# A change to a kernel

A Trainium2 kernel in raw Bass. Each change is traced through the code before it is run; then its result is given, and at the end why.

## The inputs

From the reference program:

~~~python
kernel_name = 'mk_seq_postln_d1_jaxref_r8_516b1a'
~~~

The reference program's inputs, by name, type and shape:

~~~text
L0_attn_X: float32 [8, 512, 128]
L0_attn_W_in: float32 [644, 128]
L0_attn_conv_w: float32 [384, 4]
L0_attn_conv_b: float32 [384]
L0_attn_dt_bias: float32 [4]
L0_attn_A_log: float32 [4]
L0_attn_D: float32 [4]
L0_attn_norm_w: float32 [256]
L0_attn_W_out: float32 [128, 256]
L0_ffn_w_qkv: float32 [128, 384]
L0_ffn_w_o: float32 [128, 128]
L0_ffn_g1: float32 [128]
L0_ffn_b1: float32 [128]
L0_ffn_wg: float32 [128, 8]
L0_ffn_w1: float32 [8, 128, 512]
L0_ffn_bb1: float32 [8, 512]
L0_ffn_w2: float32 [8, 512, 128]
L0_ffn_bb2: float32 [8, 128]
L0_ffn_g2: float32 [128]
L0_ffn_b2: float32 [128]
~~~

## The kernel

This version passes the check below. Parts that the changes do not touch are left out, as marked.

~~~python
import concourse.bass as bass
from concourse import mybir
from contextlib import ExitStack
F32 = mybir.dt.float32
BF16 = mybir.dt.bfloat16
U32 = mybir.dt.uint32
ALU = mybir.AluOpType
ACT = mybir.ActivationFunctionType
AX = mybir.AxisListType
P = 128
BATCH, SEQ, D = 8, 512, 128
TILES = SEQ // P
EPS = 1e-5
DI, NS, MH, HD, TAPS = 256, 64, 4, 64, 4
# ... lines 15 to 17 left out
class Row:
    def __init__(self, it, p):
        self.it, self.p = it, p
    def __call__(self, per, k):
        return self.it * (2 * per) + (self.p * per + k)
def all_rows(eng, body):
    body(0, 0, True, False)
    with eng.Fori(0, BATCH // 2 - 1) as it:
        body(it, 1, False, False)
        body(it, 2, False, False)
    body(BATCH // 2 - 1, 1, False, True)
# ... lines 29 to 31 left out
def wait_apart(eng, sem, value, passed):
    eng.wait_ge(sem, value)
    eng.sem_inc(passed, 1)
class Chain:
    def __init__(self, eng, sem, per):
        self.eng, self.sem, self.per = eng, sem, per
    def begin(self, row):
        self.row, self.n = row, 0
# ... lines 40 to 44 left out
    def wait_apart(self, passed):
        wait_apart(self.eng, self.sem, self.row(self.per, self.n), passed)
    def end(self):
        assert self.n == self.per, (self.n, self.per)
def over_partitions(row_ap, n=P):
    return bass.AP(tensor=row_ap.tensor, offset=row_ap.offset, ap=[[0, n]] + [list(x) for x in row_ap.ap])
def mamba_layer(nc, X, W_in, conv_w, conv_b, dt_bias, A_log, Dskip, norm_w, W_out, x1_dram):
    sems = []
    with ExitStack() as ctx:
        def sb(name, shape, dt=F32):
            return ctx.enter_context(nc.sbuf_tensor(name, shape, dt))
        def sem(name):
            sems.append(nc.alloc_semaphore(name))
            return sems[-1]
# ... lines 59 to 73 left out
        after = sb("after", [P, P])
        minus_half = sb("minus_half", [P, TILES])
# ... lines 76 to 106 left out
        rstd = sb("rstd", [P, TILES])
        yT = sb("yT", [P, 2, SEQ])
        r = sb("r", [P, TILES, D])
        bst = sb("bst", [P, TILES, 6])
        mv = sb("mv", [P, TILES, 2])
        rstd2 = sb("rstd2", [P, TILES])
        x1 = [sb(f"x1o{p}", [P, TILES, D]) for p in range(2)]
        ps = ctx.enter_context(nc.psum_tensor("psA", [P, 8, 512], F32))
# ... lines 115 to 131 left out
        y_ready, ss_ready, rstd_ready = sem("y_ready"), sem("ss_ready"), sem("rstd_ready")
        yT_ps, yT_sb, o_ps = sem("yT_ps"), sem("yT_sb"), sem("o_ps")
        x2_ready, r_ready, var_ready, rstd2_ready, x1_ready = sem("x2_ready"), sem("r_ready"), sem("var_ready"), sem("rstd2_ready"), sem("x1_ready")
        front_own, scan_own, tail_own, act_own, pool_own = sem("front_own"), sem("scan_own"), sem("tail_own"), sem("act_own"), sem("pool_own")
        sp_passed, pool_passed, dve_passed = sem("sp_passed_a"), sem("pool_passed_a"), sem("dve_passed_a")
        block = ctx.enter_context(nc.Block())
        x_rows = X.rearrange("b (t p) d -> b p t d", p=P)
        x1_rows = x1_dram.rearrange("b (t p) d -> b p t d", p=P)
# ... lines 140 to 174 left out
            def body(it, p, first, load, last):
                row, before = Row(it, p), Row(it, p - 1)
                if load:
                    sp.wait_ge(xT_ps, row(1, 1))
                    sp.wait_ge(x2_ready, row(1, 1))
                    sp.dma_start(xin[p % 2][:, :, :], x_rows[it * 2 + p + 2]).then_inc(x_in[p % 2], 16)
                if not first:
                    sp.wait_ge(x1_ready, before(1, 1))
                    sp.dma_start(x1_rows[it * 2 + p - 1], x1[(p - 1) % 2][:, :, :]).then_inc(x1_used[(p - 1) % 2], 16)
                if not last:
                    move_c(it, p + 1)
# ... lines 186 to 690 left out
AH, DH = 16, 8
# ... lines 692 to 696 left out
def qkv_projection(nc, x1_dram, w_qkv, q_parts, k_parts, v_dram):
    sems = []
    with ExitStack() as ctx:
        def sb(name, shape, dt=F32):
            return ctx.enter_context(nc.sbuf_tensor(name, shape, dt))
        def pair(name, shape, dt=F32):
            return [sb(f"{name}{p}", shape, dt) for p in range(2)]
        def sem(name):
            sems.append(nc.alloc_semaphore(name))
            return sems[-1]
# ... lines 707 to 710 left out
        x1 = pair("x1_b", [P, TILES, D])
# ... lines 712 to 715 left out
        ps = ctx.enter_context(nc.psum_tensor("psB0", [P, 8, 512], F32))
        w_loaded, consts, w_ordered = sem("wqkv_loaded"), sem("qkv_constants"), sem("wqk_ordered")
        x_loaded = [sem(f"x1_loaded{p}") for p in range(2)]
        stored = [sem(f"qkv_stored{p}") for p in range(2)]
# ... lines 720 to 724 left out
        x1_rows = x1_dram.rearrange("b (t p) d -> b p t d", p=P)
        v_rows = v_dram.rearrange("b (t p) d -> b p t d", p=P)
        SCALE = {"q": DH ** -0.5, "k": 1.0}
        def load(pool, it, p):
            pool.dma_start(x1[p % 2][:, :, :], x1_rows[it * 2 + p]).then_inc(x_loaded[p % 2], 16)
        @block.sync
        def _(sp):
            def store(it, p):
                row = Row(it, p)
                for n, (name, dst) in enumerate((("q", q_parts), ("k", k_parts))):
                    sp.wait_ge(third_part, row(2, n + 1))
                    sp.dma_start(dst[it * 2 + p].rearrange("s c n -> c s n"), part[name][p][:, :, :]).then_inc(stored[p], 16)
                sp.wait_ge(v_sb, row(1, 1))
                sp.dma_start(v_rows[it * 2 + p], v[p][:, :, :]).then_inc(stored[p], 16)
# ... lines 739 to 745 left out
        def _(pool):
# ... lines 747 to 757 left out
        def _(act):
# ... lines 759 to 764 left out
            def body(it, p, first, last):
                row, q = Row(it, p), p % 2
                if not last:
                    xT_copy(it, p + 1)
                act.wait_ge(stored[q], (it + p // 2) * 48)
                for n, name in enumerate("qk"):
                    act.wait_ge(proj_ps, row(3, n + 1))
                    nc.scalar.activation(part[name][q][:, 0, :], ps[:, 4 * q + 1 + n, :], ACT.Copy,
                                         scale=SCALE[name]).then_inc(first_part, 1)
                act.wait_ge(proj_ps, row(3, 3))
                nc.scalar.activation(v[q][:, :, :].rearrange("p t n -> p (t n)"), ps[:, 4 * q + 3, :], ACT.Copy).then_inc(v_sb, 1)
                for n, name in enumerate("qk"):
                    act.wait_ge(rest_ready, row(2, n + 1))
                    nc.scalar.activation(part[name][q][:, 1, :], rest[name][q][:, :], ACT.Copy).then_inc(second_part, 1)
# ... lines 779 to 781 left out
        def _(dve):
# ... lines 783 to 798 left out
        def _(pe):
# ... lines 800 to 810 left out
            def body(it, p, first, last):
                row, q = Row(it, p), p % 2
                if not last:
                    turn(it, p + 1)
                pe.wait_ge(xT_sb, row(1, 1))
                if not (isinstance(it, int) and it * 2 + p < 2):
                    pe.wait_ge(rest_ready, Row(it, p - 2)(2, 2))
                    pe.wait_ge(v_sb, Row(it, p - 2)(1, 1))
                for n in range(2):
                    nc.tensor.matmul(ps[:, 4 * q + 1 + n, :], wqk[:, n, :, :].rearrange("p d h -> p (d h)"), xT[q][:, :],
                                     start=True, stop=True).then_inc(proj_ps, 1)
                for t in range(TILES):
                    ins = nc.tensor.matmul(ps[:, 4 * q + 3, t * P:(t + 1) * P], xT[q][:, t * P:(t + 1) * P],
                                           wqkv[:, 2 * D:3 * D], start=True, stop=True)
                ins.then_inc(proj_ps, 1)
# ... lines 826 to 858 left out
    return bass.AP(tensor=ap.tensor, offset=ap.offset, ap=[[0, n]] + [list(x) for x in ap.ap])
def attention_layer(nc, x1_dram, q_parts, k_parts, v_dram, w_o, g1, b1, h_dram):
    sems = []
    with ExitStack() as ctx:
        def sb(name, shape, dt=F32):
            return ctx.enter_context(nc.sbuf_tensor(name, shape, dt))
        def pair(name, shape, dt=F32):
            return [sb(f"{name}{p}", shape, dt) for p in range(2)]
        def sem(name):
            sems.append(nc.alloc_semaphore(name))
            return sems[-1]
# ... lines 870 to 876 left out
        minus_half = sb("minus_half_c", [P, TILES])
# ... lines 878 to 892 left out
        bst = sb("bst_c", [P, TILES, 6])
        mv = sb("mv_c", [P, TILES, 2])
        rstd = sb("rstd_c", [P, TILES])
# ... lines 896 to 898 left out
        ps = ctx.enter_context(nc.psum_tensor("psB", [P, 8, 512], F32))
        S_BANK, E_BANK, PV_BANK, MISC = 0, 2, 6, 7
        S_BANKS, FIRST_BANKS = 2, 6
        w_loaded, consts, vx_made = sem("wo_loaded"), sem("att_constants"), sem("vx_made")
# ... lines 903 to 909 left out
        r_ready, var_ready, rstd_ready, nrm_ready = sem("att_r"), sem("att_var"), sem("att_rstd"), sem("att_nrm")
        gain_done, h_ready, h_stored = sem("gain_done"), sem("att_h_ready"), sem("h_stored")
        dve_own = sem("dve_own_c")
        pool_passed, dve_passed, pe_passed = sem("pool_passed_c"), sem("dve_passed_c"), sem("pe_passed_c")
        block = ctx.enter_context(nc.Block())
        x1_rows = x1_dram.rearrange("b (t p) d -> b p t d", p=P)
        h_rows = h_dram.rearrange("b (t p) d -> b p t d", p=P)
# ... lines 917 to 920 left out
        def load_group(sp, it, p, g):
            q, src, heads = p % 2, it * 2 + p, slice(4 * g, 4 * g + 4)
# ... lines 923 to 937 left out
        def _(sp):
# ... lines 939 to 951 left out
            def body(it, p, first, loads, last):
                row = Row(it, p)
                if not first:
                    sp.wait_ge(r_ready, Row(it, p - 1)(1, 0))
                    sp.dma_start(x1r[:, :, :], x1_rows[it * 2 + p - 1]).then_inc(x1r_loaded, 16)
                if loads:
                    sp.wait_ge(vx_ready, row(1, 1))
                    load_v(sp, it, p + 2)
                for g in range(GROUPS):
                    if g == GROUPS - 1 and not last:
                        store_max(sp, it, p + 1)
                    if loads:
                        sp.wait_ge(e_ps, row(NEXP, (g + 1) * NEXP // GROUPS))
                        load_group(sp, it, p + 2, g)
# ... lines 966 to 980 left out
        def _(pool):
# ... lines 982 to 999 left out
            def gain(it, p):
                row = Row(it, p)
                pool.wait_ge(nrm_ready, row(1, 1))
                nc.gpsimd.tensor_tensor(h1[:, :, :], nrm[:, :, :], g1b[:, :].unsqueeze(1).broadcast_to([P, TILES, D]),
                                        ALU.mult).then_inc(gain_done, 1)
                pool.wait_ge(gain_done, row(1, 1))
                pool.wait_ge(h_stored, row(16, 0))
                nc.gpsimd.tensor_tensor(h[:, :, :], h1[:, :, :], b1b[:, :].unsqueeze(1).broadcast_to([P, TILES, D]),
                                        ALU.add).then_inc(h_ready, 1)
                pool.wait_ge(h_ready, row(1, 1))
                pool.dma_start(h_rows[it * 2 + p], h[:, :, :]).then_inc(h_stored, 16)
# ... lines 1011 to 1034 left out
        def _(act):
            act.sem_inc(exp_ready, 1)
            def exp_unit(row, u):
# ... lines 1038 to 1040 left out
                src = ps[:, E_BANK + 2 * (u % 2):E_BANK + 2 * (u % 2) + 2, :].rearrange("p k n -> p (k n)")
                src = src[:, 0:heads * stride].rearrange("p (h n) -> p h n", n=stride)[:, :, 0:width]
# ... lines 1043 to 1055 left out
            def body(it, p, first, last):
                row, before = Row(it, p), Row(it, p - 1)
                for what, n in SCHEDULE:
                    if what == "exp":
                        exp_unit(row, n)
                    elif what == "pv" and n % TILES == TILES - 1:
                        oT_copy(row, n // TILES)
                    elif what == "last pv" and n == STEPS - 1 and not first:
                        oT_copy(before, GROUPS - 1)
                    elif what == "last out" and not first:
                        oT2_copy(before)
            all_rows(act, body)
            end = Row(BATCH // 2 - 1, 1)
# ... lines 1069 to 1071 left out
        def _(dve):
# ... lines 1073 to 1085 left out
            def max_rows(row, it, p):
                q = p % 2
                src = ps[0:TILES * AH, MISC, 0:P]
# ... lines 1089 to 1099 left out
            def heads(row, g):
                src = ps[:, MISC, :].rearrange("p (t r n) -> p t r n", t=TILES, r=4)
# ... lines 1102 to 1107 left out
                nc.vector.tensor_tensor(otok[:, :, g * 32:(g + 1) * 32].rearrange("p t (r d) -> p t r d", r=4),
                                        src[:, :, :, 0:DH], rc[:, :, :, :].broadcast_to([P, TILES, 4, DH]),
                                        ALU.mult).then_inc(otok_ready, 1)
            def residual(row):
                dve.wait_ge(o_ps, row(1, 1))
                dve.wait_ge(x1r_loaded, row(16, 16))
                dve.wait_ge(nrm_ready, row(1, 0))
                nc.vector.tensor_tensor(r[:, :, :].rearrange("p t n -> p (t n)"), ps[:, MISC, :],
                                        x1r[:, :, :].rearrange("p t n -> p (t n)"), ALU.add).then_inc(r_ready, 1)
                dve.wait_ge(r_ready, row(1, 1))
                for t in range(TILES):
                    ins = nc.vector.bn_stats(bst[:, t, :], r[:, t, :])
                ins.then_inc(dve_own, 1)
                dve.wait_ge(rstd_ready, row(2, 0))
                wait_apart(dve, dve_own, row(1, 1), dve_passed)
                for t in range(TILES):
                    ins = nc.vector.bn_aggr(mv[:, t, :], bst[:, t, :])
                ins.then_inc(var_ready, 1)
            def normalise(row):
                dve.wait_ge(var_ready, row(1, 1))
                dve.wait_ge(rstd_ready, row(2, 2))
# ... lines 1129 to 1152 left out
            end = Row(BATCH // 2 - 1, 1)
# ... lines 1154 to 1157 left out
        def _(pe):
# ... lines 1159 to 1222 left out
            pe.wait_ge(w_loaded, 48)
            pe.wait_ge(kones_loaded, 32)
            pe.wait_ge(vx_made, 4)
            def body(it, p, first, last):
                row, before, after = Row(it, p), Row(it, p - 1), Row(it, p + 1)
                for what, n in SCHEDULE:
# ... lines 1229 to 1239 left out
                    elif what == "heads":
                        if n == 0:
                            if not first:
                                pe.wait_ge(r_ready, before(1, 1))
# ... lines 1244 to 1253 left out
            end = Row(BATCH // 2 - 1, 1)
# ... lines 1255 to 1260 left out
E, TOPK, F = 8, 2, 512
FC = F // P
TOKENS = BATCH * SEQ
ALL_TILES = TOKENS // P
REGION = TOKENS + P
SLOTS = E * REGION + P
PAY = D + 1
RESULTS = TOPK * TOKENS
NOWHERE = 1 << 20
SLOT_TILES = RESULTS // P + E
ROUTE_STEPS = 29
def route(nc, h_dram, wg, slots, gates, table, w1, w2, w1s, w2s):
    sems = []
    with ExitStack() as ctx:
        def sb(name, shape, dt=F32):
            return ctx.enter_context(nc.sbuf_tensor(name, shape, dt))
        def pair(name, shape, dt=F32):
            return [sb(f"{name}{p}", shape, dt) for p in range(2)]
        def sem(name):
            sems.append(nc.alloc_semaphore(name))
            return sems[-1]
# ... lines 1282 to 1285 left out
        before = sb("before", [P, P])
# ... lines 1287 to 1308 left out
        ps = ctx.enter_context(nc.psum_tensor("psR", [P, 8, 512], F32))
# ... lines 1310 to 1322 left out
        w_loaded, consts = sem("wg_loaded"), sem("route_constants")
# ... lines 1324 to 1328 left out
        pool_passed, sp_passed = sem("pool_passed_r"), sem("sp_passed_r")
        block = ctx.enter_context(nc.Block())
        h_rows = h_dram.rearrange("b (t p) d -> b p t d", p=P)
        @block.sync
        def _(sp):
            sp.dma_start(wgs[:, :], wg).then_inc(w_loaded, 16)
            with sp.Fori(0, BATCH // 2) as it:
                for p in range(2):
                    wait_apart(sp, hT_ps, it * 2, sp_passed)
                    sp.wait_ge(scattered[p], it * (16 * TOPK * TILES))
                    for k in range(TOPK):
                        sp.dma_start(pay[k][p][:, :, 0:D], h_rows[it * 2 + p]).then_inc(h_loaded[p], 16)
            for e in range(E):
                sp.dma_start(w1s[:, e * F:(e + 1) * F], w1[e]).then_inc(moe_loaded, 16)
# ... lines 1343 to 1346 left out
        def _(pool):
# ... lines 1348 to 1362 left out
            nc.gpsimd.iota(filler[:, D:PAY].bitcast(U32), pattern=[[0, 1]], base=NOWHERE, channel_multiplier=0).then_inc(consts, 1)
# ... lines 1364 to 1369 left out
            with pool.Fori(0, BATCH // 2) as it:
                for p in range(2):
                    row = Row(it, p)
                    for k in range(TOPK):
                        wait_apart(pool, idx_ready, row(TOPK, k + 1), pool_passed)
# ... lines 1375 to 1379 left out
            pool.dma_start(slots[E * REGION:SLOTS, :], filler[:, :]).then_inc(filled, 16)
# ... lines 1381 to 1384 left out
            for p in range(2):
                pool.wait_ge(scattered[p], 16 * TOPK * TILES * (BATCH // 2))
            pool.wait_ge(filled, 16 * (E + 1))
        @block.scalar
        def _(act):
# ... lines 1390 to 1398 left out
        def _(dve):
# ... lines 1400 to 1403 left out
            with dve.Fori(0, BATCH // 2) as it:
                for p in range(2):
# ... lines 1406 to 1412 left out
                    tiles = bass.ds(it * (2 * TILES) + p * TILES, TILES)
                    dve.wait_ge(scattered[p], it * (16 * TOPK * TILES))
# ... lines 1415 to 1419 left out
                    src = lg
                    for k in range(TOPK):
# ... lines 1422 to 1426 left out
                        if k == 0:
                            step(nc.vector.scalar_tensor_tensor(out=lg2[:, :, :], in0=sel[p][:, 0, :, :], scalar=-3e38,
                                                                in1=lg[:, :, :], op0=ALU.mult, op1=ALU.add))
                            src = lg2
# ... lines 1431 to 1438 left out
                    for k in range(TOPK):
# ... lines 1440 to 1442 left out
                        dve.wait_ge(idx_ready, row(TOPK, k + 1))
# ... lines 1444 to 1469 left out
            step(v.tensor_tensor(cmp[:, :, :], cmp[:, :, :], upto[:, 0:E].unsqueeze(1).broadcast_to([1, J, E]), ALU.mult))
            step(v.tensor_reduce(begin[:, :, :], cmp[:, :, :], AX.X, ALU.add))
            step(v.tensor_scalar(live[:, :, :], whose[:, :, :], float(E), float(P), ALU.is_lt, ALU.mult))
            step(v.tensor_tensor(slot[:, :, 0], number[:, :], begin[:, :, 0], ALU.subtract))
            step(v.tensor_tensor(slot[:, :, :], slot[:, :, :], live[:, :, :], ALU.mult))
            step(v.scalar_tensor_tensor(out=slot[:, :, :], in0=whose[:, :, :], scalar=float(REGION), in1=slot[:, :, :],
                                        op0=ALU.mult, op1=ALU.add))
            step(v.tensor_copy(table[:, 0, :], slot[:, :, 0]))
            step(v.tensor_scalar(whose[:, :, :], whose[:, :, :], float(E - 1), None, ALU.min))
            step(v.tensor_scalar(table[:, 1, :], whose[:, :, 0], float(D + FC), None, ALU.mult))
            step(v.tensor_scalar(table[:, 2, :], whose[:, :, 0], float(F), None, ALU.mult))
        @block.tensor
        def _(pe):
            pe.wait_ge(w_loaded, 16)
            pe.wait_ge(consts, 9)
            with pe.Fori(0, BATCH // 2) as it:
                for p in range(2):
                    row = Row(it, p)
                    pe.wait_ge(h_loaded[p], it * (16 * TOPK) + 16 * TOPK)
# ... lines 1489 to 1499 left out
                    pe.wait_ge(idx_ready, it * (2 * TOPK))
                    nc.tensor.matmul(ps[:, 4 + p, 0:TILES * E], before[:, :], cnt[p][:, :, :].rearrange("p t e -> p (t e)"),
                                     start=True, stop=True)
                    nc.tensor.matmul(ps[:, 6 + p, 0:TILES * E], ones[:, :], cnt[p][:, :, :].rearrange("p t e -> p (t e)"),
# ... lines 1504 to 1509 stand in the diff
        self.it, self.p = it, p
        self.j = it * RING + p
        self.turn = it + p // RING
        self.ring, self.pair = p % RING, p % 2
    def shift(self, d):
        if isinstance(self.it, int) and not 0 <= self.j + d < SLOT_TILES:
            return None
        return Tile(self.it, self.p + d)
    def done(self, before=0):
        if isinstance(self.it, int) and self.j + 1 - before <= 0:
            return None
        return self.it * RING + (self.p + 1 - before)
def all_tiles(eng, body):
    for p in range(RING):
        body(Tile(0, p))
    with eng.Fori(1, SLOT_TILES // RING - 1) as it:
        for p in range(RING):
# ... lines 1527 to 1533 stand in the diff
            return ctx.enter_context(nc.sbuf_tensor(name, shape, dt))
        def ring(name, n, shape, dt=F32):
            return [sb(f"{name}{p}", shape, dt) for p in range(n)]
        def sem(name):
            sems.append(nc.alloc_semaphore(name))
            return sems[-1]
# ... lines 1540 to 1543 left out
        hin = ring("hin", RING, [P, PAY])
        dest = ring("dest", RING, [P, 1], U32)
        y = ring("y_e", RING, [P, D])
        w1t = ring("w1t", 2, [P, F])
# ... lines 1548 to 1557 stand in the diff
        y_ps, y_ready, dest_ready = sem("y_ps"), sem("ey_ready"), sem("dest_ready")
        pool_passed = sem("pool_passed_e")
        block = ctx.enter_context(nc.Block())
        def offset(eng, row, tile, bound):
            cell = table[0:1, row, tile.j:tile.j + 1] if isinstance(tile.j, int) else table[0:1, row, bass.ds(tile.j, 1)]
# ... lines 1563 to 1567 left out
        def _(sp):
            def load(tile):
# ... lines 1570 to 1572 left out
                sp.dma_start(hin[tile.ring][:, :], slots[bass.ds(at, P), :]).then_inc(h_loaded[tile.ring], 16)
            for p in range(2):
                load(Tile(0, p))
            sp.dma_start(b1s[:, :], bb1.rearrange("e (c p) -> (e c) p", p=P)).then_inc(w_loaded, 16)
# ... lines 1577 to 1586 stand in the diff
            pool.wait_ge(consts, 1)
            nc.gpsimd.affine_select(out=ident[:, :], in_=ones[:, :], compare_op=ALU.is_equal, fill=0.0, base=0,
                                    pattern=[[-1, P]], channel_multiplier=1).then_inc(consts, 1)
            def body(tile):
                wait_apart(pool, y_ready, tile.done(), pool_passed)
# ... lines 1592 to 1598 stand in the diff
        def _(act):
            def weights(tile):
                at = offset(act, 2, tile, (E - 1) * F)
                wait(act, up_ps, tile.done(2))
                nc.scalar.activation(w1t[tile.pair][:, :], w1s[:, bass.ds(at, F)], ACT.Copy).then_inc(w1_ready, 1)
            def turned(tile):
                act.wait_ge(hT_ps, tile.done())
                wait(act, up_ps, tile.done(2))
                nc.scalar.activation(hT[tile.pair][:, :], ps[:, HT_BANK + tile.pair, 0:P], ACT.Copy).then_inc(hT_sb, 1)
            def gelu(tile):
                act.wait_ge(pre_ready, tile.done())
                wait(act, y_ps, tile.done(2))
                nc.scalar.activation(gT[tile.pair][:, :, :], pre[tile.pair][:, :, :], ACT.Gelu_apprx_tanh).then_inc(g_ready, 1)
            act.wait_ge(w_loaded, 32)
# ... lines 1613 to 1615 left out
            def body(tile):
                gelu(tile)
                if tile.shift(2):
                    weights(tile.shift(2))
                    turned(tile.shift(2))
            all_tiles(act, body)
        @block.vector
        def _(dve):
            dve.wait_ge(w_loaded, 32)
# ... lines 1625 to 1628 left out
            def rows(tile):
                dve.wait_ge(h_loaded[tile.ring], (tile.turn + 1) * 16)
                dve.wait_ge(stored[tile.ring], tile.turn * 16)
                nc.vector.tensor_copy(dest[tile.ring][:, :], hin[tile.ring][:, D:PAY].bitcast(U32)).then_inc(dest_ready, 1)
            def bias(tile, at):
# ... lines 1634 to 1643 left out
            def body(tile):
                at = offset(dve, 1, tile, (E - 1) * BIAS)
                before = tile.shift(-1)
                bias(tile, at)
                rows(tile)
                if before:
                    result(before, offset(dve, 1, before, (E - 1) * BIAS))
# ... lines 1651 to 1654 left out
        def _(pe):
            pe.wait_ge(w_loaded, 32)
# ... lines 1657 to 1659 left out
            def turn(tile):
                pe.wait_ge(h_loaded[tile.ring], (tile.turn + 1) * 16)
                wait(pe, hT_sb, tile.done(2))
                nc.tensor.transpose(ps[:, HT_BANK + tile.pair, 0:P], hin[tile.ring][:, 0:D], ident[:, :]).then_inc(hT_ps, 1)
            def up(tile):
# ... lines 1665 to 1667 left out
                for c in range(FC):
                    ins = nc.tensor.matmul(ps[:, UP_BANK + tile.pair, c * P:(c + 1) * P], w1t[tile.pair][:, c * P:(c + 1) * P],
                                           hT[tile.pair][:, :], start=True, stop=True)
                ins.then_inc(up_ps, 1)
            def down(tile, at):
                pe.wait_ge(g_ready, tile.done())
                wait(pe, y_ready, tile.done(2))
                for c in range(FC):
                    ins = nc.tensor.matmul(ps[:, Y_BANK + tile.pair, 0:D], gT[tile.pair][:, c, :], w2s[:, bass.ds(at + c * D, D)],
# ... lines 1677 to 1681 left out
            def body(tile):
                if tile.shift(1):
                    up(tile.shift(1))
                at = offset(pe, 2, tile, (E - 1) * F)
                if tile.shift(2):
                    turn(tile.shift(2))
# ... lines 1688 to 1694 stand in the diff
            return ctx.enter_context(nc.sbuf_tensor(name, shape, dt))
        def pair(name, shape, dt=F32):
            return [sb(f"{name}{p}", shape, dt) for p in range(2)]
# ... lines 1698 to 1863 stand in the diff
    def dram(name, shape, dt=F32):
        return nc.dram_tensor(name, shape, dt, kind="Internal").ap()
    x1 = dram("x1_rows", (BATCH, SEQ, D))
    q_parts = dram("q_parts", (BATCH, PARTS, D, SEQ), BF16)
    k_parts = dram("k_parts", (BATCH, PARTS, D, SEQ), BF16)
    v = dram("v_rows", (BATCH, SEQ, D))
    h = dram("h_rows", (BATCH, SEQ, D))
    slots = dram("slots", (SLOTS, PAY))
    results = dram("results", (RESULTS, D))
# ... lines 1873 to 1884 stand in the diff
def kernel(**inputs):
    import numpy as np
    import concourse.bacc as bacc
    from concourse.bass_utils import run_bass_kernel_spmd
# ... lines 1889 to 1897 left out
    return result.results[0]["out_rows"]
~~~

## The check

Each version is built for the chip and then run in the instruction-level simulator with its race detector on. The run must end, and the outputs must be finite and agree with the reference within bounds. A version can fail by a data race, a semaphore race, a deadlock, NaN or inf, wrong values, a read of memory that it has not written, or a refusal by the build. The simulator fills memory that was never written with NaN and refuses most reads of bytes that still belong to an earlier tile.

## Change 1, to the kernel above

~~~diff
--- before.py
+++ after.py
@@ -1504,6 +1504,7 @@
                                      start=True, stop=True).then_inc(pos_ps, 1)
     end_stage(nc, sems)
 RING = 8
+KEEP_AT = 2
 BIAS = D + FC
 class Tile:
     def __init__(self, it, p):
@@ -1527,7 +1528,7 @@
             body(Tile(it, p))
     for p in range(RING):
         body(Tile(SLOT_TILES // RING - 1, p))
-def experts(nc, slots, w1s, bb1, w2s, bb2, table, results):
+def experts(nc, slots, w1s, bb1, w2s, bb2, table, results, x1_dram, h_dram, b2, x1s, h_all):
     sems = []
     with ExitStack() as ctx:
         def sb(name, shape, dt=F32):
@@ -1548,10 +1549,12 @@
         hT = ring("hT_e", 2, [P, P])
         pre = ring("pre", 2, [P, FC, P])
         gT = ring("gT", 2, [P, FC, P])
+        b2b = sb("b2b", [P, D])
         ps = ctx.enter_context(nc.psum_tensor("psE", [P, 8, 512], F32))
         HT_BANK, UP_BANK, Y_BANK = 0, 2, 4
         w_loaded, consts = sem("moe_biases"), sem("moe_constants")
         b1_ps, b1_ready = sem("b1_ps"), sem("b1_ready")
+        b2_loaded, x1_kept, h_kept, x1_shifted = sem("b2_loaded"), sem("x1_kept"), sem("h_kept"), sem("x1_shifted")
         h_loaded = [sem(f"slots_loaded{p}") for p in range(RING)]
         stored = [sem(f"results_stored{p}") for p in range(RING)]
         hT_ps, hT_sb, w1_ready, up_ps, pre_ready, g_ready = sem("ehT_ps"), sem("ehT_sb"), sem("w1_ready"), sem("up_ps"), sem("pre_ready"), sem("g_ready")
@@ -1577,10 +1580,20 @@
             sp.dma_start(biases[:, :, 0:D], over_partitions(bb2)).then_inc(w_loaded, 16)
             for p in range(2, RING - 1):
                 load(Tile(0, p))
+            sp.dma_start(b2b[:, :], over_partitions(b2)).then_inc(b2_loaded, 16)
+            x1_rows = x1_dram.rearrange("b (t p) d -> b p t d", p=P)
+            h_rows = h_dram.rearrange("b (t p) d -> b p t d", p=P)
+            def keep(it):
+                tiles = bass.ds(it * TILES, TILES)
+                sp.dma_start(x1s[:, tiles, :], x1_rows[it]).then_inc(x1_kept, 16)
+                sp.dma_start(h_all[:, tiles, :], h_rows[it]).then_inc(h_kept, 16)
             def body(tile):
                 if tile.shift(RING - 1):
                     load(tile.shift(RING - 1))
+                if tile.p == KEEP_AT and not (isinstance(tile.it, int) and tile.it >= BATCH):
+                    keep(tile.it)
             all_tiles(sp, body)
+            sp.wait_ge(h_kept, 16 * BATCH)
         @block.gpsimd
         def _(pool):
             nc.gpsimd.memset(ones[:, :], 1.0).then_inc(consts, 1)
@@ -1592,7 +1605,14 @@
                 nc.gpsimd.indirect_dma_start(out=results, out_offset=bass.IndirectOffsetOnAxis(ap=dest[tile.ring][:, 0:1], axis=0),
                                              in_=y[tile.ring][:, :], in_offset=None, bounds_check=RESULTS - 1,
                                              oob_is_err=False).then_inc(stored[tile.ring], 16)
+                if tile.p == KEEP_AT + 2 and not (isinstance(tile.it, int) and tile.it >= BATCH):
+                    tiles = bass.ds(tile.it * TILES, TILES)
+                    pool.wait_ge(x1_kept, tile.it * 16 + 16)
+                    nc.gpsimd.tensor_tensor(x1s[:, tiles, :], x1s[:, tiles, :], b2b[:, :].unsqueeze(1).broadcast_to([P, TILES, D]),
+                                            ALU.add).then_inc(x1_shifted, 1)
+            pool.wait_ge(b2_loaded, 16)
             all_tiles(pool, body)
+            pool.wait_ge(x1_shifted, BATCH)
             for q in range(RING):
                 pool.wait_ge(stored[q], 16 * (SLOT_TILES // RING))
         @block.scalar
@@ -1688,7 +1708,7 @@
                 down(tile, at)
             all_tiles(pe, body)
     end_stage(nc, sems)
-def last_norms(nc, x1_dram, h_dram, results, gates, g2, b2, out):
+def last_norms(nc, x1s, h_all, results, gates, g2, out):
     sems = []
     with ExitStack() as ctx:
         def sb(name, shape, dt=F32):
@@ -1698,166 +1718,178 @@
         def sem(name):
             sems.append(nc.alloc_semaphore(name))
             return sems[-1]
-        g2b, b2b = sb("g2b", [P, D]), sb("b2b", [P, D])
+        g2b = sb("g2b", [P, D])
         minus_half = sb("minus_half_l", [P, TILES])
-        x1, h = pair("x1_l", [P, TILES, D]), pair("h_l", [P, TILES, D])
         ys = pair("ys", [P, TOPK, TILES, D])
-        s = [pair(f"s{k}_", [P, TILES, D]) for k in range(TOPK)]
-        bst, mv, rs = [[sb(f"{n}{k}_l", sh) for k in range(2)] for n, sh in (("bst", [P, TILES, 6]), ("mv", [P, TILES, 2]), ("rs", [P, TILES]))]
-        n1, n2 = sb("n1", [P, TILES, D]), sb("n2", [P, TILES, D])
-        x1b = pair("x1b", [P, TILES, D])
-        r = sb("r_l", [P, TILES, D])
-        o = pair("o_l", [P, TILES, D])
+        s0, s1 = pair("s0_l", [P, TILES, D]), pair("s1_l", [P, TILES, D])
+        bst, mv, rs, shift = [[pair(f"{n}{k}_l", sh) for k in range(2)]
+                              for n, sh in (("bst", [P, TILES, 6]), ("mv", [P, TILES, 2]), ("rs", [P, TILES]), ("shift", [P, TILES]))]
+        n1, n2 = pair("n1", [P, TILES, D]), pair("n2", [P, TILES, D])
+        r, o = pair("r_l", [P, TILES, D]), pair("o_l", [P, TILES, D])
         loaded = [sem(f"moe_loaded{p}") for p in range(2)]
-        x1_loaded = [sem(f"x1_loaded_l{p}") for p in range(2)]
         stored = [sem(f"out_stored{p}") for p in range(2)]
         w_loaded, consts = sem("g2_loaded"), sem("last_constants")
-        sum_ready, var_ready, rstd_ready = sem("moe_sum"), [sem(f"lvar_ready{k}") for k in range(2)], [sem(f"lrstd_ready{k}") for k in range(2)]
-        stats_ready = [sem(f"lstats{k}") for k in range(2)]
-        shift = [sb(f"shift{k}_l", [P, TILES]) for k in range(2)]
-        x1b_ready = sem("x1b_ready")
+        half_sum, sum_ready = sem("moe_half_sum"), sem("moe_sum")
+        stats_ready, var_ready = [sem(f"lstats{k}") for k in range(2)], [sem(f"lvar_ready{k}") for k in range(2)]
+        eps_added, rstd_ready = [sem(f"leps{k}") for k in range(2)], [sem(f"lrstd_ready{k}") for k in range(2)]
         shift_ready = [sem(f"lshift{k}") for k in range(2)]
         n1_ready, gain_ready, r_ready, o_ready = sem("ln1_ready"), sem("lgain_ready"), sem("lr_ready"), sem("o_ready")
         pool_passed, dve_passed = sem("pool_passed_l"), sem("dve_passed_l")
         block = ctx.enter_context(nc.Block())
-        MOE_LOADS = 16 * (TOPK + 1)
-        def by_tile(x):
-            return x.rearrange("b (t p) d -> b p t d", p=P)
+        def old(it, p):
+            return not (isinstance(it, int) and it * 2 + p < 2)
+        def use(it, p):
+            return it + p // 2
         @block.sync
         def _(sp):
             res = results.rearrange("(k b t p) d -> k b p t d", k=TOPK, b=BATCH, p=P)
             def load_moe(it, p):
-                q, b = p % 2, it * 2 + p
-                sp.dma_start(h[q][:, :, :], by_tile(h_dram)[b]).then_inc(loaded[q], 16)
                 for k in range(TOPK):
-                    sp.dma_start(ys[q][:, k, :, :], res[k, b]).then_inc(loaded[q], 16)
-            def load_x1(it, p):
-                sp.dma_start(x1[p % 2][:, :, :], by_tile(x1_dram)[it * 2 + p]).then_inc(x1_loaded[p % 2], 16)
+                    sp.dma_start(ys[p % 2][:, k, :, :], res[k, it * 2 + p]).then_inc(loaded[p % 2], 16)
             def store(it, p):
                 sp.wait_ge(o_ready, Row(it, p)(1, 1))
-                sp.dma_start(by_tile(out)[it * 2 + p], o[p % 2][:, :, :]).then_inc(stored[p % 2], 16)
+                sp.dma_start(out.rearrange("b (t p) d -> b p t d", p=P)[it * 2 + p], o[p % 2][:, :, :]).then_inc(stored[p % 2], 16)
             load_moe(0, 0)
+            load_moe(0, 1)
             sp.dma_start(g2b[:, :], over_partitions(g2)).then_inc(w_loaded, 16)
-            sp.dma_start(b2b[:, :], over_partitions(b2)).then_inc(w_loaded, 16)
-            load_x1(0, 0)
-            load_moe(0, 1)
-            load_x1(0, 1)
-            with sp.Fori(0, BATCH // 2 - 1) as it:
+            def body(it, p, load, first):
+                if load:
+                    sp.wait_ge(sum_ready, Row(it, p)(1, 1))
+                    load_moe(it, p + 2)
+                if not first:
+                    store(it, p - 2)
+            body(0, 0, True, True)
+            body(0, 1, True, True)
+            with sp.Fori(1, BATCH // 2 - 1) as it:
                 for p in range(2):
-                    row = Row(it, p)
-                    sp.wait_ge(sum_ready, row(TOPK, TOPK))
-                    load_moe(it, p + 2)
-                    sp.wait_ge(x1b_ready, row(1, 1))
-                    load_x1(it, p + 2)
-                    store(it, p)
-            for p in range(2):
-                store(BATCH // 2 - 1, p)
+                    body(it, p, True, False)
+            end = BATCH // 2 - 1
+            for p in range(4):
+                body(end, p, False, False)
             for p in range(2):
                 sp.wait_ge(stored[p], 16 * (BATCH // 2))
         @block.gpsimd
         def _(pool):
             nc.gpsimd.memset(minus_half[:, :], -0.5).then_inc(consts, 1)
             pool.wait_ge(consts, 1)
-            pool.wait_ge(w_loaded, 32)
-            def rstd(row, k):
-                pool.wait_ge(o_ready if k else n1_ready, row(1, 0))
+            def rstd(it, p, k):
+                row, q = Row(it, p), p % 2
+                if old(it, p):
+                    pool.wait_ge(o_ready if k else n1_ready, Row(it, p - 2)(1, 1))
                 wait_apart(pool, var_ready[k], row(1, 1), pool_passed)
-                nc.gpsimd.tensor_scalar(rs[k][:, :], mv[k][:, :, 1], EPS, None, ALU.add).then_inc(rstd_ready[k], 1)
-                pool.wait_ge(rstd_ready[k], row(2, 1))
-                nc.gpsimd.tensor_tensor(rs[k][:, :], rs[k][:, :], minus_half[:, :], ALU.pow).then_inc(rstd_ready[k], 1)
-            def with_bias(it, p):
+                nc.gpsimd.tensor_scalar(rs[k][q][:, :], mv[k][q][:, :, 1], EPS, None, ALU.add).then_inc(eps_added[k], 1)
+                pool.wait_ge(eps_added[k], row(1, 1))
+                nc.gpsimd.tensor_tensor(rs[k][q][:, :], rs[k][q][:, :], minus_half[:, :], ALU.pow).then_inc(rstd_ready[k], 1)
+            def gain(it, p):
                 q = p % 2
-                wait_apart(pool, x1_loaded[q], (it + p // 2 + 1) * 16, pool_passed)
-                if not (isinstance(it, int) and it * 2 + p < 2):
-                    wait_apart(pool, r_ready, Row(it, p - 1)(1, 0), pool_passed)
-                nc.gpsimd.tensor_tensor(x1b[q][:, :, :], x1[q][:, :, :], b2b[:, :].unsqueeze(1).broadcast_to([P, TILES, D]),
-                                        ALU.add).then_inc(x1b_ready, 1)
-            def gain(row):
-                wait_apart(pool, r_ready, row(1, 0), pool_passed)
-                pool.wait_ge(n1_ready, row(1, 1))
-                nc.gpsimd.tensor_tensor(n2[:, :, :], n1[:, :, :], g2b[:, :].unsqueeze(1).broadcast_to([P, TILES, D]),
+                if old(it, p):
+                    wait_apart(pool, r_ready, Row(it, p - 2)(1, 1), pool_passed)
+                pool.wait_ge(n1_ready, Row(it, p)(1, 1))
+                nc.gpsimd.tensor_tensor(n2[q][:, :, :], n1[q][:, :, :], g2b[:, :].unsqueeze(1).broadcast_to([P, TILES, D]),
                                         ALU.mult).then_inc(gain_ready, 1)
             def body(it, p, first, last):
-                rstd(Row(it, p), 0)
                 if not first:
-                    rstd(Row(it, p - 1), 1)
-                with_bias(it, p)
-                gain(Row(it, p))
+                    gain(it, p - 1)
+                rstd(it, p, 0)
+                if not first:
+                    rstd(it, p - 1, 1)
+            pool.wait_ge(w_loaded, 16)
             all_rows(pool, body)
-            rstd(Row(BATCH // 2 - 1, 1), 1)
+            gain(BATCH // 2 - 1, 1)
+            rstd(BATCH // 2 - 1, 1, 1)
         @block.scalar
         def _(act):
-            def first_norm(row, q):
-                act.wait_ge(shift_ready[0], row(1, 1))
-                act.wait_ge(gain_ready, row(1, 0))
-                for t in range(TILES):
-                    ins = nc.scalar.activation(n1[:, t, :], s[TOPK - 1][q][:, t, :], ACT.Identity, bias=shift[0][:, t:t + 1],
-                                               scale=rs[0][:, t:t + 1])
+            def first_norm(it, p):
+                q = p % 2
+                act.wait_ge(shift_ready[0], Row(it, p)(1, 1))
+                if old(it, p):
+                    act.wait_ge(gain_ready, Row(it, p - 2)(1, 1))
+                for t in range(TILES):
+                    ins = nc.scalar.activation(n1[q][:, t, :], s1[q][:, t, :], ACT.Identity, bias=shift[0][q][:, t:t + 1],
+                                               scale=rs[0][q][:, t:t + 1])
                 ins.then_inc(n1_ready, 1)
-            def second_norm(row, it, p):
-                act.wait_ge(shift_ready[1], row(1, 1))
-                act.wait_ge(stored[p % 2], (it + p // 2) * 16)
-                for t in range(TILES):
-                    ins = nc.scalar.activation(o[p % 2][:, t, :], r[:, t, :], ACT.Identity, bias=shift[1][:, t:t + 1],
-                                               scale=rs[1][:, t:t + 1])
+            def second_norm(it, p):
+                q = p % 2
+                act.wait_ge(shift_ready[1], Row(it, p)(1, 1))
+                if old(it, p):
+                    act.wait_ge(stored[q], use(it, p) * 16)
+                for t in range(TILES):
+                    ins = nc.scalar.activation(o[q][:, t, :], r[q][:, t, :], ACT.Identity, bias=shift[1][q][:, t:t + 1],
+                                               scale=rs[1][q][:, t:t + 1])
                 ins.then_inc(o_ready, 1)
-            def body(it, p, first, last):
-                first_norm(Row(it, p), p % 2)
-                if not first:
-                    second_norm(Row(it, p - 1), it, p - 1)
-            all_rows(act, body)
-            second_norm(Row(BATCH // 2 - 1, 1), BATCH // 2 - 1, 1)
+            first_norm(0, 0)
+            first_norm(0, 1)
+            with act.Fori(0, BATCH // 2 - 1) as it:
+                for p in range(2):
+                    second_norm(it, p)
+                    first_norm(it, p + 2)
+            for p in range(2):
+                second_norm(BATCH // 2 - 1, p)
         @block.vector
         def _(dve):
-            def moments(row, x, k):
-                for t in range(TILES):
-                    ins = nc.vector.bn_stats(bst[k][:, t, :], x[:, t, :])
+            def moments(it, p, x, k):
+                row, q = Row(it, p), p % 2
+                for t in range(TILES):
+                    ins = nc.vector.bn_stats(bst[k][q][:, t, :], x[:, t, :])
                 ins.then_inc(stats_ready[k], 1)
                 wait_apart(dve, stats_ready[k], row(1, 1), dve_passed)
                 for t in range(TILES):
-                    ins = nc.vector.bn_aggr(mv[k][:, t, :], bst[k][:, t, :])
+                    ins = nc.vector.bn_aggr(mv[k][q][:, t, :], bst[k][q][:, t, :])
                 ins.then_inc(var_ready[k], 1)
-            def moe_sum(row, it, p):
+            def gate(it, p, k, t):
+                return gates[:, k, bass.ds(it * (2 * TILES) + (p * TILES + t), 1)]
+            def moe_half(it, p):
                 q = p % 2
-                dve.wait_ge(loaded[q], (it + p // 2 + 1) * MOE_LOADS)
-                if not (isinstance(it, int) and it * 2 + p < 2):
-                    dve.wait_ge(n1_ready, Row(it, p - 1)(1, 0))
-                src = h[q]
-                for k in range(TOPK):
-                    for t in range(TILES):
-                        ins = nc.vector.scalar_tensor_tensor(out=s[k][q][:, t, :], in0=ys[q][:, k, t, :],
-                                                             scalar=gates[:, k, bass.ds(it * (2 * TILES) + (p * TILES + t), 1)],
-                                                             in1=src[:, t, :], op0=ALU.mult, op1=ALU.add)
-                    ins.then_inc(sum_ready, 1)
-                    dve.wait_ge(sum_ready, row(TOPK, k + 1))
-                    src = s[k][q]
-                return src
-            def residual(row, q):
-                dve.wait_ge(gain_ready, row(1, 1))
-                dve.wait_ge(x1b_ready, row(1, 1))
-                dve.wait_ge(o_ready, row(1, 0))
-                nc.vector.tensor_tensor(r[:, :, :], n2[:, :, :], x1b[q][:, :, :], ALU.add).then_inc(r_ready, 1)
-                dve.wait_ge(r_ready, row(1, 1))
-                moments(row, r, 1)
-            def norm_shift(row, k):
-                dve.wait_ge(var_ready[k], row(1, 1))
-                dve.wait_ge(rstd_ready[k], row(2, 2))
-                dve.wait_ge(o_ready if k else n1_ready, row(1, 0))
-                nc.vector.scalar_tensor_tensor(out=shift[k][:, :], in0=mv[k][:, :, 0], scalar=-1.0, in1=rs[k][:, :],
+                dve.wait_ge(loaded[q], (use(it, p) + 1) * (16 * TOPK))
+                for t in range(TILES):
+                    ins = nc.vector.scalar_tensor_tensor(out=s0[q][:, t, :], in0=ys[q][:, 0, t, :], scalar=gate(it, p, 0, t),
+                                                         in1=h_all[:, bass.ds(it * (2 * TILES) + (p * TILES + t), 1), :].rearrange("p a n -> p (a n)"),
+                                                         op0=ALU.mult, op1=ALU.add)
+                ins.then_inc(half_sum, 1)
+            def moe_sum(it, p):
+                q = p % 2
+                dve.wait_ge(half_sum, Row(it, p)(1, 1))
+                if old(it, p):
+                    dve.wait_ge(n1_ready, Row(it, p - 2)(1, 1))
+                for t in range(TILES):
+                    ins = nc.vector.scalar_tensor_tensor(out=s1[q][:, t, :], in0=ys[q][:, 1, t, :], scalar=gate(it, p, 1, t),
+                                                         in1=s0[q][:, t, :], op0=ALU.mult, op1=ALU.add)
+                ins.then_inc(sum_ready, 1)
+                dve.wait_ge(sum_ready, Row(it, p)(1, 1))
+                moments(it, p, s1[q], 0)
+            def residual(it, p):
+                q = p % 2
+                dve.wait_ge(gain_ready, Row(it, p)(1, 1))
+                if old(it, p):
+                    dve.wait_ge(o_ready, Row(it, p - 2)(1, 1))
+                nc.vector.tensor_tensor(r[q][:, :, :], n2[q][:, :, :], x1s[:, bass.ds(it * (2 * TILES) + p * TILES, TILES), :],
+                                        ALU.add).then_inc(r_ready, 1)
+                dve.wait_ge(r_ready, Row(it, p)(1, 1))
+                moments(it, p, r[q], 1)
+            def norm_shift(it, p, k):
+                row, q = Row(it, p), p % 2
+                dve.wait_ge(rstd_ready[k], row(1, 1))
+                if old(it, p):
+                    dve.wait_ge(o_ready if k else n1_ready, Row(it, p - 2)(1, 1))
+                nc.vector.scalar_tensor_tensor(out=shift[k][q][:, :], in0=mv[k][q][:, :, 0], scalar=-1.0, in1=rs[k][q][:, :],
                                                op0=ALU.mult, op1=ALU.mult).then_inc(shift_ready[k], 1)
-            def body(it, p, first, last):
-                row, before = Row(it, p), Row(it, p - 1)
-                total = moe_sum(row, it, p)
-                moments(row, total, 0)
+            def body(it, p, first, second):
+                moe_half(it, p)
+                if not first and not second:
+                    norm_shift(it, p - 2, 1)
+                moe_sum(it, p)
                 if not first:
-                    residual(before, (p - 1) % 2)
-                norm_shift(row, 0)
-                if not first:
-                    norm_shift(before, 1)
-            all_rows(dve, body)
-            end = Row(BATCH // 2 - 1, 1)
+                    residual(it, p - 1)
+                norm_shift(it, p, 0)
+            body(0, 0, True, False)
+            body(0, 1, False, True)
+            with dve.Fori(1, BATCH // 2) as it:
+                for p in range(2):
+                    body(it, p, False, False)
+            end = BATCH // 2 - 1
+            norm_shift(end, 0, 1)
             residual(end, 1)
-            norm_shift(end, 1)
+            norm_shift(end, 1, 1)
     end_stage(nc, sems)
 def layer(nc, X, W_in, conv_w, conv_b, dt_bias, A_log, Dskip, norm_w, W_out,
           w_qkv, w_o, g1, b1, wg, w1, bb1, w2, bb2, g2, b2, out):
@@ -1873,12 +1905,15 @@
     mamba_layer(nc, X, W_in, conv_w, conv_b, dt_bias, A_log, Dskip, norm_w, W_out, x1)
     qkv_projection(nc, x1, w_qkv, q_parts, k_parts, v)
     attention_layer(nc, x1, q_parts, k_parts, v, w_o, g1, b1, h)
-    with nc.sbuf_tensor("gates", [P, TOPK, ALL_TILES], F32) as gates, \
-            nc.sbuf_tensor("table", [1, 3, SLOT_TILES], U32) as table:
+    with ExitStack() as kept:
+        gates = kept.enter_context(nc.sbuf_tensor("gates", [P, TOPK, ALL_TILES], F32))
+        table = kept.enter_context(nc.sbuf_tensor("table", [1, 3, SLOT_TILES], U32))
+        x1s = kept.enter_context(nc.sbuf_tensor("x1s", [P, ALL_TILES, D], F32))
+        h_all = kept.enter_context(nc.sbuf_tensor("h_all", [P, ALL_TILES, D], F32))
         with nc.sbuf_tensor("w1s", [P, E * F], F32) as w1s, nc.sbuf_tensor("w2s", [P, E * F], F32) as w2s:
             route(nc, h, wg, slots, gates, table, w1, w2, w1s, w2s)
-            experts(nc, slots, w1s, bb1, w2s, bb2, table, results)
-        last_norms(nc, x1, h, results, gates, g2, b2, out)
+            experts(nc, slots, w1s, bb1, w2s, bb2, table, results, x1, h, b2, x1s, h_all)
+        last_norms(nc, x1s, h_all, results, gates, g2, out)
 INPUTS = ["L0_attn_X", "L0_attn_W_in", "L0_attn_conv_w", "L0_attn_conv_b", "L0_attn_dt_bias", "L0_attn_A_log",
           "L0_attn_D", "L0_attn_norm_w", "L0_attn_W_out", "L0_ffn_w_qkv", "L0_ffn_w_o", "L0_ffn_g1", "L0_ffn_b1",
           "L0_ffn_wg", "L0_ffn_w1", "L0_ffn_bb1", "L0_ffn_w2", "L0_ffn_bb2", "L0_ffn_g2", "L0_ffn_b2"]
~~~

### Trace

1. Hunks in order.
 - `KEEP_AT = 2` is added.
 - `experts` takes `x1_dram, h_dram, b2, x1s, h_all`, with new buffer `b2b` and semaphores `b2_loaded`, `x1_kept`, `h_kept`, `x1_shifted`.
 - SP loads `b2b` and calls `keep(it)` once per turn.
 - Pool adds `b2b` to four tiles of `x1s` at `tile.p == 4`.
 - `last_norms` drops its x1 and h loads. It doubles `bst, mv, rs, shift, n1, n2, r` by parity and reorders all five engines.
 - `layer` allocates `x1s` and `h_all`, each [128, 32, 128] fp32.

2. Space. `x1s` and `h_all` are 32*128*4 = 16,384 bytes each per partition. With `w1s` and `w2s`, also 16,384 each, that makes 64 KiB plus `gates` and `table`. In `experts`, `hin` is 8*516 bytes and `y` 8*512 bytes, and the other printed buffers are a few KiB. In `last_norms`, `ys` takes 2*4096 bytes and six pairs of 2048 bytes take 24 KiB, after the weights are freed. Some `route` buffers are left out, so no full total can be formed. Nothing printed approaches 208 KiB.

3. Coverage of keep. SLOT_TILES = 8192/128 + 8 = 72, so there are 9 turns. Turn 0 is static, turns 1 to 7 are in Fori, and turn 8 is static. The guard excludes `tile.it >= 8`, so `keep` runs for 0..7. It writes tiles 0-3, 4-7, ..., 28-31, which is all 32. Pool adds on the same slices. `pool.wait_ge(x1_shifted, BATCH)` and `sp.wait_ge(h_kept, 16 * BATCH)` count all eight. Every byte that `last_norms` reads is therefore written under the right name.

4. Operand legality. Pool's add has SBUF operands only, fp32, with `b2b` broadcast in a middle dimension along the free axis. The in-place access has the same pattern in and out. `b2b` is covered by `pool.wait_ge(b2_loaded, 16)`, its only increment. These close.

5. Does `pool.wait_ge(x1_kept, tile.it * 16 + 16)` identify its own DMA? All eight x1 loads increment the single semaphore `x1_kept`. Take it=0: Pool waits for 16 after the scatter of tile 4. SP issues x1 load 0 at tile 2 and x1 load 1 at tile 10. If load 1 can be in flight before that wait has passed, its increments can fill the count. The Trainium skill's DMA page warns of exactly this: two DMAs in flight on one semaphore can meet the first wait early, and completion is not FIFO per issuing engine.

6. What holds SP back before load 1? Before its `keep(1)` at tile 10, SP ran `load(tile.shift(7))` for tile 17. The waits in `load` are left out. Reuse of `hin[1]`, last held by tile 9, naturally requires `hT_ps` and `dest_ready` for tile 9. `rows(tile 9)` on DVE waits for `stored[1]` >= 16, which is the scatter of tile 1. Pool issues that scatter three tiles before its `x1_kept` wait. An edge that passed through that wait would need the scatter of tile 5 or later, since the scatter of tile 4 is issued before the wait. DVE reaches that edge only at `rows(tile 13)`.

7. Could another path supply the edge? PE's `turn` and `down` wait on `h_loaded`, `hT_sb`, `g_ready` and `y_ready`; the waits of `up` are left out. The printed ACT waits are on PE and DVE. None of these waits on Pool past the scatters. `x1_shifted` is waited on only by Pool itself, at the end. SP never waits on `x1_kept`. From the printed lines, load it+1 is ordered neither after the completion of load it nor after Pool's wait for it. To reach Pool's wait through a scatter, the hidden line would need one at least four tiles younger than slot reuse needs.

8. A middle trip, it=4: Pool waits for 80 at tile 36. SP may issue load 5 at tile 42, once tile 41 is consumed, which needs the scatter of tile 33. The gap is the same. If load 5 raises the semaphore while load 4 is partial, Pool reads `x1s[:, 16:20, :]` while the DMA writes it. For the last, it=7, no later load exists, so that wait is sound. `h_kept` is waited on only in total and is sound.

9. By contrast, the removed code used `x1_loaded` by parity, and SP waited for `x1b_ready` before the next load. Both protections go with the removed block. `h_loaded` and `stored` in this stage are still one per ring slot.

10. `last_norms`, the guards by `old(it, p)`. With a register `it`, `old` is always True. In Pool's `all_rows` the Fori starts at 0, and `body(it, 1)` calls `gain(it, 0)`. Its wait value is Row(it,-2)(1,1) = 2*it - 1, which is -1 at it=0. `rstd(it, 0, 1)` also gives -1. On DVE at it=1, `norm_shift(it, -2, 1)` waits for Row(1,-4)(1,1) = 2 - 3 = -1. Signed comparison makes these no-ops; an unsigned one would hang. The Trainium skill does not say which applies, so this stays a secondary risk.

11. `last_norms`, order of progress.
 - Row 0: DVE does half, sum, moments and shift 0. ACT does n1(0).
 - Row 1: DVE does sum(1), and its residual(0) waits for gain(0), which Pool issues first in its body for row 1. Then Pool does rstd(1,0) and rstd(0,1), with variances from moments(1) and residual(0). No cycle.
 - Row 2: norm_shift(0,1) needs rstd[1] >= 1, sum(2) needs n1 >= 1, and residual(1) needs gain >= 2 from n1(1).
 - Final: DVE runs norm_shift(6,1), residual(7), norm_shift(7,1). Pool runs gain(7), rstd(7,1). These match.

12. Buffer reuse there. `ys` is reloaded after `sum_ready`, and DVE's queue runs the first half before the second. `s1[q]` is overwritten after n1 of two rows earlier. `n2[q]` waits for `r_ready` of two rows earlier, and `r[q]` waits for `o_ready`. `o[q]` waits for `stored[q]` at 16*use. `load_moe(it, p + 2)` follows `sum_ready` for the same parity, and DVE reached that sum only after the `loaded` wait, so `loaded[q]` never has two rows in flight. `bst` of two rows earlier was consumed before `var_ready`, which later rstd, shift and norm steps transitively cover. These hold.

13. Weighing. The shared `x1_kept` semaphore comes first in program order and needs no unusual timing to be reported: the later increment has no order against the earlier wait. The possible overlap of data follows from it, so the semaphore race is met first. The negative waits in `last_norms` come later and depend on comparison semantics. The forecast is a semaphore race on `x1_kept`. The remaining doubt is whether the hidden waits of `load` add an order, and whether same-queue DMA increments count as ordered.

Verdict before the run: it fails with a semaphore race (chance of passing: 27 in 100).

### Result

The version failed with a semaphore race.

~~~text
SemaphoreRace: SP (I-7294) increments semaphore 105:x1_kept from 16 to 32 and is not ordered after Pool (I-7467)'s wait for it >= 16, which can be met by SP (I-7123) (incremented it to 16) and also by this update: on hardware the wait may pass after either.
~~~

## Trying a fix

Steps 5 to 8 found this fault. SP (I-7123) is x1 load 0 and SP (I-7294) load 1. The increment from 16 to 32 has no order after Pool (I-7467)'s wait for 16. `x1_shifted` can supply the missing edge to each later load.

~~~diff
--- before.py
+++ after.py
@@ -1586,4 +1586,5 @@
             def keep(it):
                 tiles = bass.ds(it * TILES, TILES)
+                sp.wait_ge(x1_shifted, it)
                 sp.dma_start(x1s[:, tiles, :], x1_rows[it]).then_inc(x1_kept, 16)
                 sp.dma_start(h_all[:, tiles, :], h_rows[it]).then_inc(h_kept, 16)
~~~

Load `it` now follows Pool's add `it - 1`, hence Pool's wait for load `it - 1`. Add `it` waits for load `it`, so `x1_shifted` has no early increment either. No cycle arises: SP at tile 8*it+2 waits for Pool at tile 8*it-4, whose inputs were issued before. The main doubt is the unchanged wait values of -1 in `last_norms`, which an unsigned comparison would turn into a deadlock. Chance of passing: 77 in 100.

The patched version stopped with an error in the simulator.

~~~text
ValueError: sem-ge-reg wait on semaphore #120 (lr_ready) compares with register Pool_tmp_10508 = -1, which the hardware reads as unsigned 4294967295. A wait value must be between 0 and 2147483647.
~~~

### A second try, on top of the first

The first fault is gone: no race on `x1_kept` is reported, and a fault that it hid now shows. Pool's wait on #120 (`lr_ready`, the name of `r_ready` in `last_norms`) compares with -1. `all_rows` runs `body(it, 1)` from it=0, which calls `gain(it, 0)`. A register `it` makes `old` true, and `Row(it, -2)(1, 1)` is 2*it-1. `rstd(it, 0, 1)` has the same value on `o_ready`. On DVE, `norm_shift(it, -2, 1)` waits at it=1 for `Row(1, -4)(1, 1)`, also -1. Step 10 listed all three. These first uses have nothing to wait for, so the rows that reach them need an integer `it`, with which `old` skips the wait. Pool's rows 0 and 1 and DVE's rows 2 and 3 leave their loops, and later waits stay exact.

~~~diff
--- before.py
+++ after.py
@@ -1796,5 +1796,9 @@
                     rstd(it, p - 1, 1)
             pool.wait_ge(w_loaded, 16)
-            all_rows(pool, body)
+            body(0, 0, True, False)
+            body(0, 1, False, False)
+            with pool.Fori(1, BATCH // 2) as it:
+                for p in range(2):
+                    body(it, p, False, False)
             gain(BATCH // 2 - 1, 1)
             rstd(BATCH // 2 - 1, 1, 1)
@@ -1885,5 +1889,7 @@
             body(0, 0, True, False)
             body(0, 1, False, True)
-            with dve.Fori(1, BATCH // 2) as it:
+            for p in range(2):
+                body(1, p, False, False)
+            with dve.Fori(2, BATCH // 2) as it:
                 for p in range(2):
                     body(it, p, False, False)
~~~

Pool's loop starts at it=1, where its lowest wait is `Row(1, -3)(1, 1)` = 0. DVE's starts at it=2, where `Row(2, -4)(1, 1)` is 1. Each engine still runs rows 0 to 7 once, in the same order, so no count or buffer changes. ACT and SP reach no negative value. The stage has not yet run to its end, so a further race or a wrong value there is the remaining risk. Chance of passing: 86 in 100.

The patched version passed the check.

The pass confirms the pair: the wait on `x1_shifted` and the loops without a negative wait. It tested neither alone, and nothing was run on a chip. The first try's claim that no cycle arises rests in part on left-out lines, such as the waits in `load`; the passing run met no deadlock. The patch cures both faults. It gives up overlap of an x1 load with Pool's previous add, and SP's later loads queue behind that wait. "Pool's rows 0 and 1 [...] leave their loops": row 0 was already outside, and row 7 moved in.

## Why change 1 failed

The first rule stands behind the first message, which names the order that is missing: an increment that a wait did not count, and that could also meet it, must be ordered after the wait or after the increments that it counted. Before the change `x1_loaded` by parity and SP's wait for `x1b_ready` gave that order.

The second rule is the simulator's: a wait value in a register may not be negative, since the hardware reads it as unsigned. Before the change these waits looked back at most to `Row(it, p - 1)(1, 0)`, which is 0 at it=0, p=1. The change looks back to `Row(it, p - 2)(1, 1)` and calls it with `p - 1` on Pool and `p - 2` on DVE, while `old` cannot skip a register's first trip.

A chip can be harmed by the first fault too. The Trainium skill's page "DMA: Bandwidth & Descriptors" says that a later DMA's early engines can fill a shared count, so Pool could add to slices not yet landed. No run measured how often that would happen.

The trace in hindsight. Steps 5 to 7 decided the first fault. They rest in part on the left-out lines of `load`, as the trace says; the message settles that nothing there orders the pair. Step 10 found the second fault and its values recount to -1. The second message settles the doubt that the step left open: the comparison is unsigned, and the simulator refuses such a wait before it could hang. Step 13 ranked the two rightly, since the race was reported first.

Three false statements. Step 1 says that `last_norms` "reorders all five engines"; it has blocks for SP, Pool, ACT and DVE only, so four. It also says that SP calls `keep(it)` "once per turn"; the guard leaves out turn 8, as step 3 has it. Step 7: "The printed ACT waits are on PE and DVE"; `act.wait_ge(w_loaded, 32)` waits on SP's DMAs. It adds no edge from Pool.

The space total of step 2, unfinished for left-out buffers, is settled for the build and the simulator by the pass of the patched version.

To carry over. When loads into separate slices share one DMA semaphore and a consumer on another queue waits for intermediate counts, check that each later load is ordered after the consumer's earlier wait, or after the completion of the loads which that wait counts. Separate semaphores for loads that can be in flight together also avoid the fault. Slot reuse of other buffers may reach back too few steps to supply that order. Where a guard skips a wait only for an integer index, compute the wait's value on the first trip of each loop that passes a register: it must not be negative.
